# A change to a kernel

A Trainium2 kernel in raw Bass. Each change is traced through the code before it is run; then its result is given, and at the end why.

## The inputs

From the reference program:

~~~python
kernel_name = 'mk_flamingo_gated_d1_seqx_r4_1e13eb'
~~~

The reference program's inputs, by name, type and shape:

~~~text
x: float32 [2, 1024, 256]
ctx_1024: float32 [2, 77, 256]
g_xattn: float32 [1]
g_ffn: float32 [1]
L0_xattn_Wq: float32 [256, 512]
L0_xattn_Wk: float32 [256, 512]
L0_xattn_Wv: float32 [256, 512]
L0_xattn_Wo: float32 [512, 256]
L0_xattn_bo: float32 [256]
L0_ffn_w1: float32 [1024, 256]
L0_ffn_b1: float32 [1024]
L0_ffn_w2: float32 [256, 1024]
L0_ffn_b2: float32 [256]
~~~

## The kernel

This version passes the check below.

~~~python
from contextlib import ExitStack
import concourse.bass as bass
from concourse import mybir
ALU = mybir.AluOpType
ACT = mybir.ActivationFunctionType
AX = mybir.AxisListType
F32 = mybir.dt.float32
BF16 = mybir.dt.bfloat16
F32R = mybir.dt.float32r
P = 128
B, N, D = 2, 1024, 256
M = 77
H, HD = 8, 64
INNER = H * HD
F = 1024
DK = D // P
PAIRS = H // 2
HALF = H // 2 * M
HM = H * M
MP = 2 * M
MC = -(-(HM + 1) // P)
HMP = MC * P
FC = F // P
TB = N // P
GROUPS = TB
TILES = B * TB
SCALE = float(HD) ** -0.5
EPS = 1e-5
RND = 1.5 * 2.0 ** 23
QMAX, QMIN = 127.0, -128.0
AQ, WQ = 16.0, 64.0
OFF = 128.0
EARLY, LATE = 4, TILES - 2
WARM = (5, 2)
assert all(MP * j >= P * j and MP * (j + 1) <= P * (j + 2) for j in range(PAIRS))
WINDOW = 2 * P
BLOCK = WINDOW + MP - P
PARTS = ((0, 0), (0, 1), (1, 0))
def flamingo_kernel(nc, x, ctx_in, g_xattn, g_ffn, wq, wk, wv, wo, bo, w1, b1, w2, b2, out):
    x_v = x.rearrange("b (p t) d -> p b t d", p=P)
    out_v = out.rearrange("b (p t) d -> p b t d", p=P)
    with ExitStack() as stack:
        def sb(name, shape, dt=F32):
            return stack.enter_context(nc.sbuf_tensor(name, shape, dt))
        def ps(name, shape):
            return stack.enter_context(nc.psum_tensor(name, shape, F32))
        def sem(name):
            return stack.enter_context(nc.semaphore(name))
        x_sb = sb("x_sb", [P, B, TB, D])
        ctx_sb = sb("ctx_sb", [M, B, D])
        wq_sb = sb("wq_sb", [P, DK, INNER])
        wk_sb = sb("wk_sb", [P, DK, INNER])
        wv_sb = sb("wv_sb", [P, DK, INNER])
        wo_sb = sb("wo_sb", [P, PAIRS, D])
        w1_sb = sb("w1_sb", [P, FC, D])
        w2_sb = sb("w2_sb", [P, DK, F])
        bo_sb = sb("bo_sb", [1, D])
        g_sb = sb("g_sb", [1, 2])
        b1_sb = sb("b1_sb", [FC, P])
        b2_sb = sb("b2_sb", [1, D])
        ident = sb("ident", [P, P])
        ident_b = sb("ident_b", [P, P], BF16)
        ones_row = sb("ones_row", [1, P])
        bias_row_at = sb("bias_row_at", [1, P])
        neg_off = sb("neg_off", [P, 1], BF16)
        ones3 = sb("ones3", [3, P], BF16)
        warm = sb("warm", [P, 512], BF16)
        mhalf = sb("mhalf", [P, B, 2])
        ctxT = sb("ctxT", [P, DK, MP])
        wqT = sb("wqT", [P, PAIRS, D])
        kz = sb("kz", [P, B, PAIRS, MP])
        vz = sb("vz", [P, B, PAIRS * BLOCK])
        a_sb = sb("a_sb", [P, 2, DK, B, HM], F32R)
        u_sb = sb("u_sb", [P, 2, B * MC, D], F32R)
        w1q = sb("w1q", [P, FC, D], BF16)
        w2q = sb("w2q", [P, DK, F], BF16)
        w1T = sb("w1T", [P, DK, F], BF16)
        w2T = sb("w2T", [P, FC, D], BF16)
        b1z = sb("b1z", [P, FC])
        b1t = sb("b1t", [P, FC])
        b2t = sb("b2t", [1, D])
        b2r = sb("b2r", [1, D])
        b2parts = sb("b2parts", [1, 3, D], BF16)
        b2rows = sb("b2rows", [3, D], BF16)
        tg = sb("tg", [P, 2])
        st1 = sb("st1", [P, B, TB, 6])
        mv1 = sb("mv1", [P, B, TB, 2])
        nm1 = sb("nm1", [P, B, TB])
        nb1 = sb("nb1", [P, B, TB, 1])
        ve1 = sb("ve1", [P, B, TB])
        rstd1 = sb("rstd1", [P, B, TB, 1])
        xn = sb("xn", [P, 2, D])
        xT = sb("xT", [P, 2, 2, DK, P], F32R)
        mx = sb("mx", [P, 2, H])
        probs = sb("probs", [P, 2, HMP])
        den = sb("den", [P, 2, H])
        rden = sb("rden", [P, 2, H])
        pT = sb("pT", [P, 2, 2, HMP], F32R)
        pT_full = sb("pT_full", [P, HMP])
        st2 = sb("st2", [P, 2, 6])
        mv2 = sb("mv2", [P, 2, 2])
        ve2 = sb("ve2", [P, 2, 1])
        rstd2 = sb("rstd2", [P, 2, 1])
        nm2 = sb("nm2", [P, 2, 1])
        nb2 = sb("nb2", [P, 2, 1])
        yf = sb("yf", [P, 2, D])
        yi = sb("yi", [P, 2, D], BF16)
        x2T = sb("x2T", [P, GROUPS, DK, B, P], BF16)
        hid = sb("hid", [P, GROUPS, FC, B, P], BF16)
        sc_ps = ps("sc_ps", [P, 2, 512])
        tr_ps = ps("tr_ps", [P, 1024])
        h_ps = ps("h_ps", [P, 2, 512])
        of_ps = ps("of_ps", [P, 2, 512])
        o_ps, f_ps = of_ps[:, 0, :], of_ps[:, 1, :]
        pT_ps = tr_ps[:, 0:HMP]
        xT_ps = tr_ps[:, HMP:HMP + D]
        attn_ps = o_ps[:, 0:D]
        ffn_ps = f_ps[:, 0:D]
        x2T_ps = f_ps[:, D:D + D // 2].bitcast(BF16)
        sc_v = sc_ps[:, :, 0:HALF].rearrange("p a (h m) -> p a h m", m=M)
        vz_blocks = vz[:, :, :].rearrange("p b (j c) -> p b j c", c=BLOCK)
        kz_blocks = kz[:, :, :, :]
        def blocks_of(z, j, q):
            return z[HD * q:HD * q + HD, :, 2 * j:2 * j + 2, M * q:M * q + M].rearrange("p b c m -> p c b m")
        tr_banks = tr_ps[:, :].rearrange("p (a m) -> p a m", a=2)
        a_banks = [banks[:, :, 0:HALF] for banks in (sc_ps[:, :, :], tr_banks, h_ps[:, :, :], of_ps[:, :, :])]
        def a_of(n, part):
            return a_sb[:, part, n % 2, n // 2, :].rearrange("p (a m) -> p a m", a=2)
        u_banks = (tr_ps[:, 0:512], tr_ps[:, 512:1024], h_ps[:, 0, :], h_ps[:, 1, :], o_ps)
        def pair_bank(j, rows):
            return tr_ps[rows, 512 * j:512 * j + 2 * MP].rearrange("p (c b m) -> p c b m", c=2, b=B)
        x_in = [sem(f"x_in{j}") for j in range(4)]
        ctx_in_s = sem("ctx_in")
        wk_in, wq_in, wv_in, wo_in, w1_in, w2_in = (sem(n) for n in ("wk_in", "wq_in", "wv_in", "wo_in", "w1_in", "w2_in"))
        small_in = sem("small_in")
        b2rows_in = sem("b2rows_in")
        zeroed, consts = sem("zeroed"), sem("consts")
        dve_consts, warm_set = sem("dve_consts"), sem("warm_set")
        ctxT_psum, ctxT_ready = sem("ctxT_psum"), sem("ctxT_ready")
        small_psum, tg_ready = sem("small_psum"), sem("tg_ready")
        wqT_psum, wqT_ready = sem("wqT_psum"), sem("wqT_ready")
        k_psum, k01_ready, k23_ready = sem("k_psum"), sem("k01_ready"), sem("k23_ready")
        a_psum, a_ready = sem("a_psum"), sem("a_ready")
        v_psum, v_ready = sem("v_psum"), sem("v_ready")
        u_psum, u_ready = sem("u_psum"), sem("u_ready")
        b1_step, b2_step, b2_psum = sem("b1_step"), sem("b2_step"), sem("b2_psum")
        w1_step, w2_step = sem("w1_step"), sem("w2_step")
        wT_psum, wT_ready = sem("wT_psum"), sem("wT_ready")
        st1_done, mv1_ready, ve1_ready, rstd1_ready = sem("st1_done"), sem("mv1_ready"), sem("ve1_ready"), sem("rstd1_ready")
        pow1_done, pow2_done = sem("pow1_done"), sem("pow2_done")
        a_high, u_high = sem("a_high"), sem("u_high")
        pT_high, pT_copied, xT_high = sem("pT_high"), sem("pT_copied"), sem("xT_high")
        xn_ready, xT_psum, xT_ready = sem("xn_ready"), sem("xT_psum"), sem("xT_ready")
        scores_ready, max_ready, centered = sem("scores_ready"), sem("max_ready"), sem("centered")
        exp_done, den_ready, rden_ready, probs_ready = sem("exp_done"), sem("den_ready"), sem("rden_ready"), sem("probs_ready")
        pT_psum, pT_low, attn_psum, x1_ready = sem("pT_psum"), sem("pT_low"), sem("attn_psum"), sem("x1_ready")
        st2_done, mv2_ready, ve2_ready, rstd2_ready = sem("st2_done"), sem("mv2_ready"), sem("ve2_ready"), sem("rstd2_ready")
        yf_ready, yi_ready, x2T_psum, x2T_ready = sem("yf_ready"), sem("yi_ready"), sem("x2T_psum"), sem("x2T_ready")
        ffn_psum, result_ready = sem("ffn_psum"), sem("result_ready")
        hid_psum, hid_rounded, hid_ready = sem("hid_psum"), sem("hid_rounded"), sem("hid_ready")
        last_rounded = sem("last_rounded")
        stored = sem("stored")
        block = stack.enter_context(nc.Block())
        def pairs_of(c):
            return [j for j in range(PAIRS) if j in (c - 1, c)]
        def groups(eng, slot):
            for g in range(0, 3):
                for i in range(2):
                    slot(g, i)
            with eng.Fori(3, GROUPS - 1) as g:
                for i in range(2):
                    slot(g, i, steady=True)
            for i in range(2):
                slot(GROUPS - 1, i)
        def by_vector(g, i):
            return isinstance(g, int) and not EARLY <= 2 * g + i < LATE
        def live(g, i, lag, steady, tiles=TILES):
            return steady or 0 <= 2 * g + i - lag < tiles
        last_hidden = (h_ps[:, 0, :], h_ps[:, 1, :], tr_ps[:, 0:512], tr_ps[:, 512:1024])
        last_ffn = {TILES - 6: sc_ps[:, 0, 0:D], TILES - 4: o_ps[:, 0:D], TILES - 3: sc_ps[:, 0, 0:D], TILES - 2: o_ps[:, 0:D], TILES - 1: sc_ps[:, 1, 0:D]}
        @block.sync
        def _(sp):
            sp.dma_start(ctx_sb[:, :, :], ctx_in.rearrange("b m d -> m b d")).then_inc(ctx_in_s, 16)
            sp.dma_start(wk_sb[:, :, :], wk.rearrange("(c p) n -> p c n", p=P)).then_inc(wk_in, 16)
            for b in range(B):
                sp.dma_start(x_sb[:, b, 0:2, :], x_v[:, b, 0:2, :]).then_inc(x_in[0], 16)
            sp.dma_start(wq_sb[:, :, :], wq.rearrange("(c p) n -> p c n", p=P)).then_inc(wq_in, 16)
            sp.dma_start(g_sb[:, 0:1], g_xattn.rearrange("(a n) -> a n", a=1)).then_inc(small_in, 16)
            sp.dma_start(g_sb[:, 1:2], g_ffn.rearrange("(a n) -> a n", a=1)).then_inc(small_in, 16)
            sp.dma_start(bo_sb[:, :], bo.rearrange("(a n) -> a n", a=1)).then_inc(small_in, 16)
            sp.dma_start(b1_sb[:, :], b1.rearrange("(c p) -> c p", p=P)).then_inc(small_in, 16)
            sp.dma_start(b2_sb[:, :], b2.rearrange("(a n) -> a n", a=1)).then_inc(small_in, 16)
            for b in range(B):
                sp.dma_start(x_sb[:, b, 2:4, :], x_v[:, b, 2:4, :]).then_inc(x_in[1], 16)
            sp.dma_start(w1_sb[:, :, :], w1.rearrange("(c p) n -> p c n", p=P)).then_inc(w1_in, 16)
            sp.dma_start(wv_sb[:, :, :], wv.rearrange("(c p) n -> p c n", p=P)).then_inc(wv_in, 16)
            sp.dma_start(wo_sb[:, :, :], wo.rearrange("(c p) n -> p c n", p=P)).then_inc(wo_in, 16)
            for b in range(B):
                sp.dma_start(x_sb[:, b, 4:6, :], x_v[:, b, 4:6, :]).then_inc(x_in[2], 16)
            sp.dma_start(w2_sb[:, :, :], w2.rearrange("(c p) n -> p c n", p=P)).then_inc(w2_in, 16)
            for b in range(B):
                sp.dma_start(x_sb[:, b, 6:8, :], x_v[:, b, 6:8, :]).then_inc(x_in[3], 16)
            sp.wait_ge(b2_step, 9)
            for r in range(3):
                sp.dma_start(b2rows[r:r + 1, :], b2parts[:, r, :]).then_inc(b2rows_in, 16)
            with sp.Fori(0, GROUPS - 1) as g:
                sp.wait_ge(result_ready, 2 * g + 2)
                sp.dma_start(out_v[:, :, g, :], x_sb[:, :, g, :]).then_inc(stored, 16)
            for i in range(B):
                sp.wait_ge(result_ready, TILES - 1 + i)
                sp.dma_start(out_v[:, i, GROUPS - 1, :], x_sb[:, i, GROUPS - 1, :]).then_inc(stored, 16)
            sp.wait_ge(stored, 16 * (GROUPS + 1))
        @block.gpsimd
        def _(pool):
            nc.gpsimd.memset(ident[:, :], 0.0).then_inc(zeroed, 1)
            nc.gpsimd.memset(bias_row_at[:, :], 0.0).then_inc(zeroed, 1)
            pool.wait_ge(zeroed, 2)
            nc.gpsimd.affine_select(out=ident[:, :], in_=ident[:, :], compare_op=ALU.not_equal, fill=1.0, base=0,
                                    pattern=[[-1, P]], channel_multiplier=1).then_inc(consts, 1)
            at = HM - (MC - 1) * P
            nc.gpsimd.memset(bias_row_at[:, at:at + 1], 1.0).then_inc(consts, 1)
            nc.gpsimd.memset(ones_row[:, :], 1.0).then_inc(consts, 1)
            pool.wait_ge(consts, 3)
            nc.gpsimd.tensor_copy(ident_b[:, :], ident[:, :]).then_inc(consts, 1)
            nc.gpsimd.memset(kz[:, :, :, :], 0.0).then_inc(consts, 1)
            nc.gpsimd.memset(vz[:, :, :], 0.0).then_inc(consts, 1)
            nc.gpsimd.memset(mhalf[:, :, :], -0.5).then_inc(consts, 1)
            nc.gpsimd.memset(neg_off[:, :], -OFF).then_inc(consts, 1)
            nc.gpsimd.memset(ones3[:, :], 1.0).then_inc(consts, 1)
            pool.wait_ge(consts, 9)
            def rstd_first(j):
                t = slice(2 * j, 2 * j + 2)
                pool.wait_ge(mv1_ready, 4 * (j + 1))
                nc.gpsimd.tensor_scalar(ve1[:, :, t], mv1[:, :, t, 1], EPS, 1.0, ALU.add, ALU.mult).then_inc(ve1_ready, 1)
                nc.gpsimd.tensor_scalar(nm1[:, :, t], mv1[:, :, t, 0], -1.0, 1.0, ALU.mult, ALU.mult).then_inc(ve1_ready, 1)
                pool.wait_ge(ve1_ready, 2 * j + 2)
                nc.gpsimd.tensor_tensor(rstd1[:, :, t, 0], ve1[:, :, t], mhalf[:, :, :], ALU.pow).then_inc(pow1_done, 1)
                pool.wait_ge(pow1_done, j + 1)
                nc.gpsimd.tensor_tensor(nb1[:, :, t, 0], nm1[:, :, t], rstd1[:, :, t, 0], ALU.mult).then_inc(rstd1_ready, 1)
            def softmax_scale(g, i):
                pool.wait_ge(rden_ready, 2 * g + i + 1)
                v = probs[:, i, 0:HM].rearrange("p (h m) -> p h m", m=M)
                nc.gpsimd.tensor_tensor(v, v, rden[:, i, :].unsqueeze(2).to_broadcast([P, H, M]),
                                        ALU.mult).then_inc(probs_ready, 1)
            def rstd_second(g, i):
                pool.wait_ge(ve2_ready, 2 * g + i + 1)
                nc.gpsimd.tensor_tensor(rstd2[:, i, :], ve2[:, i, :], mhalf[:, 0, 0:1], ALU.pow).then_inc(pow2_done, 1)
                pool.wait_ge(pow2_done, 2 * g + i + 1)
                nc.gpsimd.tensor_tensor(nb2[:, i, :], nm2[:, i, :], rstd2[:, i, :], ALU.mult).then_inc(rstd2_ready, 1)
            def probsT_low(g, i):
                pool.wait_ge(pT_copied, 2 * g + i + 1)
                nc.gpsimd.tensor_tensor(pT[:, i, 1, :], pT_full[:, :], pT[:, i, 0, :].bitcast(F32), ALU.subtract).then_inc(pT_low, 1)
            def round_weights(w, step):
                nc.gpsimd.tensor_scalar(w, w, WQ, RND, ALU.mult, ALU.add).then_inc(step, 1)
                pool.wait_ge(step, 1)
                nc.gpsimd.tensor_scalar(w, w, 1.0, -RND, ALU.mult, ALU.add).then_inc(step, 1)
            def hidden_bias():
                pool.wait_ge(b1_step, 1)
                nc.gpsimd.tensor_scalar(b1t[:, :], b1t[:, :], WQ, RND, ALU.mult, ALU.add).then_inc(b1_step, 1)
                pool.wait_ge(b1_step, 2)
                nc.gpsimd.tensor_scalar(b1t[:, :], b1t[:, :], RND, QMAX, ALU.subtract, ALU.min).then_inc(b1_step, 1)
                pool.wait_ge(b1_step, 3)
                nc.gpsimd.tensor_scalar(b1t[:, :], b1t[:, :], QMIN, AQ / WQ, ALU.max, ALU.mult).then_inc(b1_step, 1)
                pool.wait_ge(b1_step, 4)
                nc.gpsimd.tensor_scalar(b1z[:, :], b1t[:, :], 1.0, OFF, ALU.mult, ALU.add).then_inc(b1_step, 1)
            def output_bias():
                nc.gpsimd.tensor_scalar(b2t[:, :], b2_sb[:, :], WQ, RND, ALU.mult, ALU.add).then_inc(b2_step, 1)
                pool.wait_ge(b2_step, 1)
                nc.gpsimd.tensor_scalar(b2t[:, :], b2t[:, :], RND, QMAX, ALU.subtract, ALU.min).then_inc(b2_step, 1)
                pool.wait_ge(b2_step, 2)
                nc.gpsimd.tensor_scalar(b2t[:, :], b2t[:, :], QMIN, 1.0 / WQ, ALU.max, ALU.mult).then_inc(b2_step, 1)
            def output_bias_part(part):
                step = 4 + 2 * part
                if part > 0:
                    pool.wait_ge(b2_step, step - 1)
                    rest = b2t if part == 1 else b2r
                    nc.gpsimd.tensor_tensor(b2r[:, :], rest[:, :], b2parts[:, part - 1, :], ALU.subtract).then_inc(b2_step, 1)
                pool.wait_ge(b2_step, step)
                nc.gpsimd.tensor_copy(b2parts[:, part, :], b2r[:, :] if part else b2t[:, :]).then_inc(b2_step, 1)
            rstd_first(0)
            pool.wait_ge(w1_in, 16)
            round_weights(w1_sb[:, :, :], w1_step)
            rstd_first(1)
            pool.wait_ge(w2_in, 16)
            round_weights(w2_sb[:, :, :], w2_step)
            softmax_scale(0, 0)
            softmax_scale(0, 1)
            rstd_first(2)
            hidden_bias()
            output_bias()
            def slot(g, i, steady=False):
                if live(g, i, 1, steady):
                    rstd_second(g - 1 + i, 1 - i)
                if not steady and 2 * g + i == 1:
                    rstd_first(3)
                if not steady and 2 * g + i == 3:
                    output_bias_part(1)
                if live(g, i, 0, steady) and not by_vector(g, i):
                    probsT_low(g, i)
                if live(g, i, -1, steady) and (steady or g + i > 0):
                    softmax_scale(g + i, 1 - i)
                if not steady and 2 * g + i == 2:
                    output_bias_part(0)
                if not steady and 2 * g + i == 3:
                    output_bias_part(2)
            groups(pool, slot)
            rstd_second(GROUPS - 1, 1)
        @block.scalar
        def _(act):
            def normalise_first(g, i):
                if isinstance(g, int) and g < GROUPS - 1:
                    act.wait_ge(rstd1_ready, min(g // 2 + 1, 4) if g < 3 else 4)
                if not isinstance(g, int) or g > 0:
                    act.wait_ge(xT_psum, 2 * g + i - 1)
                nc.scalar.activation(xn[:, i, :], x_sb[:, i, g, :], ACT.Identity, bias=nb1[:, i, g, :],
                                     scale=rstd1[:, i, g, :]).then_inc(xn_ready, 1)
            act.wait_ge(ctxT_psum, 1)
            nc.scalar.copy(ctxT[:, :, :].rearrange("p c n -> p (c n)"), sc_ps[:, 0, 0:DK * MP]).then_inc(ctxT_ready, 1)
            act.wait_ge(consts, 5)
            act.wait_ge(k_psum, 1)
            for q in range(2):
                rows = slice(HD * q, HD * q + HD)
                nc.scalar.copy(blocks_of(kz_blocks, 0, q), pair_bank(0, rows)).then_inc(k01_ready, 1)
            for j in range(2):
                act.wait_ge(wqT_psum, j + 1)
                nc.scalar.copy(wqT[:, 2 * j:2 * j + 2, :].rearrange("p c n -> p (c n)"), h_ps[:, j, :]).then_inc(wqT_ready, 1)
            normalise_first(0, 0)
            normalise_first(0, 1)
            for n in range(2 * B):
                if n == 2:
                    act.wait_ge(xT_psum, 2)
                    nc.scalar.copy(xT[:, :, 0, :, :].rearrange("p i c n -> p i (c n)"),
                                   o_ps[:, :].rearrange("p (i n) -> p i n", i=2)).then_inc(xT_high, 2)
                act.wait_ge(a_psum, n + 1)
                nc.scalar.copy(a_of(n, 0), a_banks[n]).then_inc(a_high, 1)
            act.wait_ge(consts, 9)
            for j in range(2):
                act.wait_ge(v_psum, j + 1)
                for q in range(2):
                    nc.scalar.copy(blocks_of(vz_blocks, j, q), pair_bank(j, slice(HD * q, HD * q + HD))).then_inc(v_ready, 1)
            def xT_copy(g, i):
                act.wait_ge(xT_psum, 2 * g + i + 1)
                nc.scalar.copy(xT[:, i, 0, :, :].rearrange("p c n -> p (c n)"), xT_ps).then_inc(xT_high, 1)
            def exponentials(g, i):
                act.wait_ge(centered, 2 * g + i + 1)
                nc.scalar.activation(probs[:, i, 0:HM], probs[:, i, 0:HM], ACT.Exp, scale=SCALE).then_inc(exp_done, 1)
            exponentials(0, 0)
            act.wait_ge(small_psum, 2)
            nc.scalar.activation(tg[:, :], f_ps[:, 0:2], ACT.Tanh).then_inc(tg_ready, 1)
            nc.scalar.copy(b1t[:, :], f_ps[:, 8:8 + FC]).then_inc(b1_step, 1)
            for n in range(B * MC // 2):
                if n == 1:
                    exponentials(0, 1)
                act.wait_ge(u_psum, n + 1)
                nc.scalar.copy(u_sb[:, 0, 2 * n:2 * n + 2, :].rearrange("p c n -> p (c n)"), u_banks[n]).then_inc(u_high, 1)
            def pT_copy(g, i):
                act.wait_ge(pT_psum, 2 * g + i + 1)
                nc.scalar.copy(pT[:, i, 0, :], pT_ps).then_inc(pT_high, 1)
                if not by_vector(g, i):
                    if not isinstance(g, int) or 2 * g + i > EARLY:
                        act.wait_ge(pT_low, 2 * g + i - EARLY)
                    nc.scalar.copy(pT_full[:, :], pT_ps).then_inc(pT_copied, 1)
            def normalise_second(g, i):
                T = 2 * g + i
                act.wait_ge(rstd2_ready, T + 1)
                if not isinstance(g, int) or g > 0:
                    act.wait_ge(yi_ready, T - 1)
                nc.scalar.activation(yf[:, i, :], x_sb[:, i, g, :], ACT.Identity, bias=nb2[:, i, 0:1],
                                     scale=rstd2[:, i, 0:1]).then_inc(yf_ready, 1)
            def hidden_round(g, half):
                for n in range(2):
                    act.wait_ge(hid_psum, 4 * g + 2 * half + n + 1)
                    for c in range(2):
                        chunk = 4 * half + 2 * n + c
                        ins = nc.scalar.activation(hid[:, g, chunk, :, :].rearrange("p b r -> p (b r)"),
                                                   h_ps[:, n, D * c:D * c + D], ACT.Identity,
                                                   bias=b1z[:, chunk:chunk + 1])
                    ins.then_inc(hid_rounded, 1)
            def weightsT_copy(n):
                act.wait_ge(wT_psum, n + 1)
                dst = (w1T, w1T, w2T, w2T)[n]
                dst = dst[:, :, :].rearrange("p a b -> p (a b)")[:, 1024 * (n % 2):1024 * (n % 2) + 1024]
                scale = (1 / WQ, 1 / WQ, 1 / (WQ * AQ), 1 / (WQ * AQ))[n]
                nc.scalar.activation(dst, h_ps[:, n % 2, :].bitcast(BF16), ACT.Copy, scale=scale).then_inc(wT_ready, 1)
            def slot(g, i, steady=False):
                if live(g, i, -2, steady):
                    normalise_first(g + 1, i)
                if live(g, i, 0, steady):
                    pT_copy(g, i)
                if live(g, i, 1, steady):
                    normalise_second(g - 1 + i, 1 - i)
                if live(g, i, -1, steady) and (steady or g + i > 0):
                    exponentials(g + i, 1 - i)
                if live(g, i, -2, steady):
                    xT_copy(g + 1, i)
                if live(g, i, 3, steady):
                    if not steady and g == 1:
                        act.wait_ge(b1_step, 5)
                    hidden_round(g - 2 + i, 1 - i)
                if not steady and g == 0:
                    weightsT_copy(2 * i)
                    weightsT_copy(2 * i + 1)
            groups(act, slot)
            last = GROUPS - 1
            hidden_round(last - 1, 1)
            normalise_second(last, 1)
            for half in range(2):
                act.wait_ge(hid_psum, 4 * last + 2 * half + 1)
                for c in range(2):
                    chunk = 4 * half + c
                    ins = nc.scalar.activation(hid[:, last, chunk, :, :].rearrange("p b r -> p (b r)"),
                                               last_hidden[2 * half][:, D * c:D * c + D], ACT.Identity,
                                               bias=b1z[:, chunk:chunk + 1])
                ins.then_inc(hid_rounded, 1)
        @block.vector
        def _(dve):
            nc.vector.memset(warm[:, :], 1.0).then_inc(warm_set, 1)
            nc.vector.memset(probs[:, :, HM:HM + 1], 1.0).then_inc(dve_consts, 1)
            nc.vector.memset(probs[:, :, HM + 1:HMP], 0.0).then_inc(dve_consts, 1)
            def stats_first(j):
                dve.wait_ge(x_in[j], 16 * B)
                for n in range(4):
                    b, t = n % 2, 2 * j + n // 2
                    nc.vector.bn_stats(st1[:, b, t, :], x_sb[:, b, t, :]).then_inc(st1_done, 1)
                for n in range(4):
                    b, t = n % 2, 2 * j + n // 2
                    dve.wait_ge(st1_done, 4 * j + n + 1)
                    nc.vector.bn_aggr(mv1[:, b, t, :], st1[:, b, t, :]).then_inc(mv1_ready, 1)
            def bound_weights(w, wq_out, step):
                dve.wait_ge(step, 2)
                nc.vector.tensor_scalar(wq_out, w, QMIN, QMAX, ALU.max, ALU.min).then_inc(step, 1)
            def center(g, i):
                T = 2 * g + i
                dve.wait_ge(scores_ready, T + 1)
                nc.vector.tensor_reduce(mx[:, i, :].rearrange("p (a h) -> p a h", a=2), sc_v, AX.X,
                                        ALU.max).then_inc(max_ready, 1)
                dve.wait_ge(max_ready, T + 1)
                if not isinstance(g, int) or g > 0:
                    dve.wait_ge(pT_psum, T - 1)
                nc.vector.tensor_tensor(probs[:, i, 0:HM].rearrange("p (a h m) -> p a h m", a=2, m=M), sc_v,
                                        mx[:, i, :].rearrange("p (a h) -> p a h", a=2).unsqueeze(3)
                                        .to_broadcast([P, 2, H // 2, M]), ALU.subtract).then_inc(centered, 1)
            stats_first(0)
            dve.wait_ge(consts, 5)
            dve.wait_ge(k_psum, 2)
            for q in range(2):
                nc.vector.tensor_copy(blocks_of(kz_blocks, 1, q), pair_bank(1, slice(HD * q, HD * q + HD))).then_inc(k23_ready, 1)
            stats_first(1)
            for n in range(2 * B):
                if n == 2:
                    dve.wait_ge(xT_high, 2)
                    nc.vector.tensor_tensor(xT[:, :, 1, :, :].rearrange("p i c n -> p i (c n)"),
                                            o_ps[:, :].rearrange("p (i n) -> p i n", i=2),
                                            xT[:, :, 0, :, :].rearrange("p i c n -> p i (c n)").bitcast(F32),
                                            ALU.subtract).then_inc(xT_ready, 2)
                if n == 3:
                    center(0, 0)
                dve.wait_ge(a_high, n + 1)
                nc.vector.tensor_tensor(a_of(n, 1), a_banks[n], a_of(n, 0).bitcast(F32), ALU.subtract).then_inc(a_ready, 1)
            def denominators(g, i):
                T = 2 * g + i
                dve.wait_ge(exp_done, T + 1)
                nc.vector.tensor_reduce(den[:, i, :], probs[:, i, 0:HM].rearrange("p (h m) -> p h m", m=M), AX.X,
                                        ALU.add).then_inc(den_ready, 1)
                dve.wait_ge(den_ready, T + 1)
                nc.vector.reciprocal(rden[:, i, :], den[:, i, :]).then_inc(rden_ready, 1)
            stats_first(2)
            denominators(0, 0)
            center(0, 1)
            for n in range(B * MC // 2):
                if n == 1:
                    denominators(0, 1)
                if n == 2:
                    bound_weights(w1_sb[:, :, :], w1q[:, :, :], w1_step)
                if n == 3:
                    stats_first(3)
                dve.wait_ge(u_high, n + 1)
                nc.vector.tensor_tensor(u_sb[:, 1, 2 * n:2 * n + 2, :].rearrange("p c n -> p (c n)"), u_banks[n],
                                        u_sb[:, 0, 2 * n:2 * n + 2, :].rearrange("p c n -> p (c n)").bitcast(F32),
                                        ALU.subtract).then_inc(u_ready, 1)
            def residual(g, i):
                dve.wait_ge(attn_psum, 2 * g + i + 1)
                nc.vector.scalar_tensor_tensor(out=x_sb[:, i, g, :], in0=attn_ps, scalar=tg[:, 0:1],
                                               in1=x_sb[:, i, g, :], op0=ALU.mult, op1=ALU.add).then_inc(x1_ready, 1)
            def stats_second(g, i):
                nc.vector.bn_stats(st2[:, i, :], x_sb[:, i, g, :]).then_inc(st2_done, 1)
            def variance_second(g, i):
                nc.vector.bn_aggr(mv2[:, i, :], st2[:, i, :]).then_inc(mv2_ready, 1)
                dve.wait_ge(mv2_ready, 2 * g + i + 1)
                nc.vector.tensor_scalar(ve2[:, i, :], mv2[:, i, 1:2], EPS, 1.0 / (AQ * AQ), ALU.add, ALU.mult)
                nc.vector.tensor_scalar(nm2[:, i, :], mv2[:, i, 0:1], -1.0, None, ALU.mult).then_inc(ve2_ready, 1)
            def round_second(g, i):
                T = 2 * g + i
                dve.wait_ge(yf_ready, T + 1)
                if not isinstance(g, int) or g > 0:
                    dve.wait_ge(x2T_psum, T - 1)
                nc.vector.tensor_scalar(yi[:, i, :], yf[:, i, :], RND, RND, ALU.add, ALU.subtract).then_inc(yi_ready, 1)
            def rowsT_low(g, i):
                dve.wait_ge(xT_high, 2 * g + i + 1)
                nc.vector.tensor_tensor(xT[:, i, 1, :, :].rearrange("p c n -> p (c n)"), xT_ps,
                                        xT[:, i, 0, :, :].rearrange("p c n -> p (c n)").bitcast(F32),
                                        ALU.subtract).then_inc(xT_ready, 1)
            def x2T_copy(g, i):
                dve.wait_ge(x2T_psum, 2 * g + i + 1)
                nc.vector.tensor_scalar(x2T[:, g, :, i, :], x2T_ps.rearrange("p (c r) -> p c r", c=DK), QMAX, QMIN,
                                        ALU.min, ALU.max).then_inc(x2T_ready, 1)
            def hidden_bound(g, half):
                dve.wait_ge(hid_rounded, 4 * g + 2 * half + 2)
                v = hid[:, g, 4 * half:4 * half + 4, :, :].rearrange("p c b r -> p (c b r)")
                nc.vector.tensor_scalar(v, v, OFF, OFF + QMAX, ALU.max, ALU.min).then_inc(hid_ready, 1)
            def result(g, i, src=None):
                dve.wait_ge(ffn_psum, 2 * g + i + 1)
                nc.vector.scalar_tensor_tensor(out=x_sb[:, i, g, :], in0=ffn_ps if src is None else src, scalar=tg[:, 1:2],
                                               in1=x_sb[:, i, g, :], op0=ALU.mult, op1=ALU.add).then_inc(result_ready, 1)
            def output_bias_offset():
                dve.wait_ge(b2_step, 3)
                dve.wait_ge(b2_psum, 1)
                nc.vector.tensor_tensor(b2t[:, :], h_ps[0:1, 0, 0:D], b2t[:, :], ALU.add).then_inc(b2_step, 1)
            def probsT_low(g, i):
                T = 2 * g + i
                dve.wait_ge(pT_high, T + 1)
                nc.vector.tensor_tensor(pT[:, i, 1, :], pT_ps, pT[:, i, 0, :].bitcast(F32), ALU.subtract).then_inc(pT_copied, 1)
            def slot(g, i, steady=False):
                last_tile = not steady and 2 * g + i == TILES - 1
                if last_tile:
                    hidden_bound(g - 2, i)
                if live(g, i, 1, steady):
                    residual(g - 1 + i, 1 - i)
                    dve.wait_ge(x1_ready, 2 * g + i)
                if live(g, i, 2, steady):
                    x2T_copy(g - 1, i)
                if live(g, i, 1, steady):
                    stats_second(g - 1 + i, 1 - i)
                    dve.wait_ge(st2_done, 2 * g + i)
                if live(g, i, 4, steady) and not last_tile:
                    hidden_bound(g - 2, i)
                if live(g, i, 1, steady):
                    variance_second(g - 1 + i, 1 - i)
                if live(g, i, -1, steady):
                    if steady or g + i > 0:
                        center(g + i, 1 - i)
                if live(g, i, 0, steady) and by_vector(g, i):
                    probsT_low(g, i)
                if not steady and 2 * g + i == LATE:
                    denominators(g, 1)
                if live(g, i, 1, steady):
                    round_second(g - 1 + i, 1 - i)
                if not steady and g + i == 0:
                    bound_weights(w2_sb[:, :, :], w2q[:, :, :], w2_step)
                if live(g, i, 5, steady):
                    result(g - 3 + i, 1 - i, last_ffn[TILES - 6] if last_tile else None)
                if live(g, i, -1, steady, LATE + 1) and (steady or g + i > 0):
                    denominators(g + i, 1 - i)
                if live(g, i, -2, steady):
                    rowsT_low(g + 1, i)
                if not steady and 2 * g + i == 2:
                    output_bias_offset()
            groups(dve, slot)
            last = GROUPS - 1
            residual(last, 1)
            dve.wait_ge(x1_ready, TILES)
            stats_second(last, 1)
            x2T_copy(last, 0)
            dve.wait_ge(st2_done, TILES)
            variance_second(last, 1)
            hidden_bound(last - 1, 0)
            result(last - 2, 1)
            hidden_bound(last - 1, 1)
            round_second(last, 1)
            x2T_copy(last, 1)
            result(last - 1, 0, last_ffn[TILES - 4])
            for half in range(2):
                dve.wait_ge(hid_psum, 4 * last + 2 * half + 2)
                for c in range(2):
                    chunk = 4 * half + 2 + c
                    ins = nc.vector.tensor_scalar(hid[:, last, chunk, :, :].rearrange("p b r -> p (b r)"),
                                                  last_hidden[2 * half + 1][:, D * c:D * c + D], b1z[:, chunk:chunk + 1],
                                                  None, ALU.add)
                ins.then_inc(last_rounded, 1)
                dve.wait_ge(last_rounded, half + 1)
                dve.wait_ge(hid_rounded, 4 * last + half + 1)
                v = hid[:, last, 4 * half:4 * half + 4, :, :].rearrange("p c b r -> p (c b r)")
                nc.vector.tensor_scalar(v, v, OFF, OFF + QMAX, ALU.max, ALU.min).then_inc(hid_ready, 1)
            for T in range(TILES - 3, TILES):
                result(T // 2, T % 2, last_ffn[T])
        @block.tensor
        def _(pe):
            def warm_up(times):
                for _ in range(times):
                    nc.tensor.matmul(f_ps[:, :], warm[:, 0:P], warm[:, :], start=True, stop=True)
            pe.wait_ge(warm_set, 1)
            warm_up(WARM[0])
            pe.wait_ge(consts, 4)
            pe.wait_ge(ctx_in_s, 16)
            for c in range(DK):
                for b in range(B):
                    ins = nc.tensor.transpose(sc_ps[:, 0, MP * c + M * b:MP * c + M * b + M],
                                              ctx_sb[:, b, P * c:P * c + P], ident[0:M, 0:M])
            ins.then_inc(ctxT_psum, 1)
            warm_up(WARM[1])
            pe.wait_ge(wk_in, 16)
            pe.wait_ge(ctxT_ready, 1)
            def keysT(w, done):
                for j in range(PAIRS):
                    at = 512 * (j // 2) + MP * (j % 2)
                    for c in range(DK):
                        ins = nc.tensor.matmul(tr_ps[:, at:at + MP], w[:, c, P * j:P * j + P], ctxT[:, c, :],
                                               start=(c == 0), stop=(c == DK - 1))
                    if j % 2:
                        ins.then_inc(done, 1)
            keysT(wk_sb, k_psum)
            pe.wait_ge(wq_in, 16)
            for j in range(PAIRS):
                for c in range(DK):
                    ins = nc.tensor.transpose(h_ps[:, j // 2, D * (j % 2) + P * c:D * (j % 2) + P * c + P],
                                              wq_sb[:, c, P * j:P * j + P], ident[:, :])
                if j % 2:
                    ins.then_inc(wqT_psum, 1)
            def rowsT(g, i):
                T = 2 * g + i
                pe.wait_ge(xn_ready, T + 1)
                pe.wait_ge(pT_copied, T - 1)
                for c in range(DK):
                    ins = nc.tensor.transpose(xT_ps[:, P * c:P * c + P], xn[:, i, P * c:P * c + P], ident[:, :])
                ins.then_inc(xT_psum, 1)
            def score_weights(n):
                b, c = n // 2, n % 2
                for j in range(PAIRS):
                    if n == 0 and j == 0:
                        pe.wait_ge(wqT_ready, 1)
                        pe.wait_ge(k01_ready, 2)
                    if n == 0 and j == 2:
                        pe.wait_ge(wqT_ready, 2)
                        pe.wait_ge(k23_ready, 2)
                    at = MP * (j % 2)
                    ins = nc.tensor.matmul(a_banks[n][:, j // 2, at:at + MP], wqT[:, j, P * c:P * c + P], kz[:, b, j, :],
                                           start=True, stop=True)
                ins.then_inc(a_psum, 1)
            score_weights(0)
            score_weights(1)
            for i in range(2):
                pe.wait_ge(xn_ready, i + 1)
                for c in range(DK):
                    ins = nc.tensor.transpose(o_ps[:, D * i + P * c:D * i + P * c + P], xn[:, i, P * c:P * c + P], ident[:, :])
                ins.then_inc(xT_psum, 1)
            score_weights(2)
            def scores(g, i):
                T = 2 * g + i
                pe.wait_ge(xT_high, T + 1)
                if not isinstance(g, int) or T > 0:
                    pe.wait_ge(centered, T)
                for p, q in PARTS:
                    if p == 1:
                        pe.wait_ge(xT_ready, T + 1)
                    for c in range(DK):
                        for a in range(2):
                            first, last = (c, p, q) == (0, *PARTS[0]), (c, p, q) == (DK - 1, *PARTS[-1])
                            ins = nc.tensor.matmul(sc_ps[:, a, 0:HALF], xT[:, i, p, c, :],
                                                   a_sb[:, q, c, i, HALF * a:HALF * a + HALF], start=first, stop=last)
                ins.then_inc(scores_ready, 1)
            pe.wait_ge(a_ready, 2)
            scores(0, 0)
            pe.wait_ge(xT_ready, 2)
            score_weights(3)
            pe.wait_ge(wv_in, 16)
            keysT(wv_sb, v_psum)
            pe.wait_ge(a_ready, 4)
            scores(0, 1)
            pe.wait_ge(small_in, 16 * 5)
            nc.tensor.matmul(f_ps[:, 0:2], ones_row[:, :], g_sb[:, :], start=True, stop=True).then_inc(small_psum, 1)
            nc.tensor.transpose(f_ps[:, 8:8 + FC], b1_sb[:, :], ident[0:FC, 0:FC]).then_inc(small_psum, 1)
            pe.wait_ge(wo_in, 16)
            pe.wait_ge(v_ready, 4)
            for n in range(B * MC):
                b, c = n // MC, n % MC
                dst = u_banks[n // 2][:, D * (n % 2):D * (n % 2) + D]
                js = pairs_of(c)
                for j in js:
                    ins = nc.tensor.matmul(dst, vz[:, b, WINDOW * j + P * (c - j):WINDOW * j + P * (c - j) + P], wo_sb[:, j, :],
                                           start=(j == js[0]), stop=(j == js[-1] and c < MC - 1))
                if c == MC - 1:
                    ins = nc.tensor.matmul(dst, bias_row_at[:, :], bo_sb[:, :], start=False, stop=True)
                if n % 2:
                    ins.then_inc(u_psum, 1)
            def probsT(g, i):
                T = 2 * g + i
                pe.wait_ge(probs_ready, T + 1)
                if not isinstance(g, int) or T > 0:
                    pe.wait_ge(pT_copied, T)
                else:
                    pe.wait_ge(u_ready, 2)
                pe.wait_ge(xT_ready, min(T + 2, TILES) if isinstance(g, int) else T + 2)
                for c in range(MC):
                    ins = nc.tensor.transpose(pT_ps[:, P * c:P * c + P], probs[:, i, P * c:P * c + P], ident[:, :])
                ins.then_inc(pT_psum, 1)
            def attend(g, i, between=None):
                T = 2 * g + i
                pe.wait_ge(pT_high, T + 1)
                if not isinstance(g, int) or T > 0:
                    pe.wait_ge(x1_ready, T)
                else:
                    pe.wait_ge(u_ready, B * MC // 2)
                for p, q in PARTS:
                    if p == 1:
                        if between is not None:
                            between()
                        if by_vector(g, i):
                            pe.wait_ge(pT_copied, T + 1)
                        else:
                            pe.wait_ge(pT_low, T + 1 - EARLY)
                    for c in range(MC):
                        first, last = (c, p, q) == (0, *PARTS[0]), (c, p, q) == (MC - 1, *PARTS[-1])
                        ins = nc.tensor.matmul(attn_ps, pT[:, i, p, P * c:P * c + P], u_sb[:, q, MC * i + c, :],
                                               start=first, stop=last)
                ins.then_inc(attn_psum, 1)
            def quantisedT(g, i):
                T = 2 * g + i
                pe.wait_ge(yi_ready, T + 1)
                if not isinstance(g, int) or T > 0:
                    pe.wait_ge(x2T_ready, T)
                if not isinstance(g, int) or T > 3:
                    pe.wait_ge(result_ready, T - 3)
                for c in range(DK):
                    ins = nc.tensor.transpose(x2T_ps[:, P * c:P * c + P], yi[:, i, P * c:P * c + P], ident_b[:, :])
                ins.then_inc(x2T_psum, 1)
            def hidden(g, half):
                pe.wait_ge(x2T_ready, 2 * g + 2)
                if isinstance(g, int) and g + half == 0:
                    pe.wait_ge(wT_ready, 4)
                    pe.wait_ge(b2_step, 4)
                for n in range(2):
                    if not isinstance(g, int) or g + half > 0:
                        pe.wait_ge(hid_rounded, 4 * g + 2 * half + n - 1)
                    for c in range(2):
                        chunk = 4 * half + 2 * n + c
                        for k in range(DK):
                            ins = nc.tensor.matmul(h_ps[:, n, D * c:D * c + D], w1T[:, k, P * chunk:P * chunk + P],
                                                   x2T[:, g, k, :, :].rearrange("p b r -> p (b r)"),
                                                   start=(k == 0), stop=(k == DK - 1))
                    ins.then_inc(hid_psum, 1)
            def ffn_half(g, i, half, dst):
                pe.wait_ge(hid_ready, 2 * g + half + 1)
                for c in range(FC // 2 * half, FC // 2 * (half + 1)):
                    nc.tensor.matmul(dst, hid[:, g, c, i, :], w2T[:, c, :], start=(c == 0), stop=False)
            def ffn_bias(dst):
                nc.tensor.matmul(dst, ones3[:, :], b2rows[:, :], start=False, stop=True).then_inc(ffn_psum, 1)
            def ffn_out(g, i, dst=ffn_ps):
                T = 2 * g + i
                if not isinstance(g, int) or 0 < T < TILES - 4 and T != TILES - 6:
                    pe.wait_ge(result_ready, T)
                    pe.wait_ge(x2T_ready, T + 4)
                if isinstance(g, int) and T == 0:
                    pe.wait_ge(x2T_ready, 4)
                    pe.wait_ge(b2rows_in, 16 * 3)
                ffn_half(g, i, 0, dst)
                ffn_half(g, i, 1, dst)
                ffn_bias(dst)
            def weights1T(k):
                pe.wait_ge(w1_step, 3)
                pe.wait_ge(u_ready, 3 + k)
                for c in range(FC):
                    ins = nc.tensor.transpose(h_ps[:, k, :].bitcast(BF16)[:, P * c:P * c + P],
                                              w1q[:, c, P * k:P * k + P], ident_b[:, :])
                ins.then_inc(wT_psum, 1)
            def weights2T():
                pe.wait_ge(w2_step, 3)
                for n in range(2):
                    pe.wait_ge(wT_ready, 1 + n)
                    for c in range(FC // 2):
                        for k in range(DK):
                            ins = nc.tensor.transpose(h_ps[:, n, :].bitcast(BF16)[:, D * c + P * k:D * c + P * k + P],
                                                      w2q[:, k, P * (4 * n + c):P * (4 * n + c) + P], ident_b[:, :])
                    ins.then_inc(wT_psum, 1)
            def output_offset():
                pe.wait_ge(wT_ready, 4)
                for c in range(FC):
                    ins = nc.tensor.matmul(h_ps[0:1, 0, 0:D], neg_off[:, :], w2T[:, c, :], start=(c == 0), stop=(c == FC - 1))
                ins.then_inc(b2_psum, 1)
            def slot(g, i, steady=False):
                if live(g, i, -1, steady) and (steady or g + i > 0):
                    scores(g + i, 1 - i)
                last_tile = not steady and 2 * g + i == TILES - 1
                if last_tile:
                    pe.wait_ge(centered, TILES)
                    ffn_out(g - 2, 0, last_ffn[TILES - 6])
                if live(g, i, 0, steady):
                    probsT(g, i)
                if not steady and g + i == 0:
                    weights1T(0)
                    weights1T(1)
                if not steady and g == 0 and i == 1:
                    weights2T()
                if not steady and 2 * g + i == 2:
                    output_offset()
                if live(g, i, 3, steady):
                    hidden(g - 2 + i, 1 - i)
                if live(g, i, 5, steady) and not last_tile:
                    ffn_out(g - 3 + i, 1 - i)
                if not steady and 2 * g + i < EARLY:
                    attend(g, i, between=lambda: rowsT(g + 1, i))
                else:
                    if live(g, i, -2, steady):
                        rowsT(g + 1, i)
                    if live(g, i, 0, steady):
                        attend(g, i)
                if live(g, i, 1, steady):
                    quantisedT(g - 1 + i, 1 - i)
            groups(pe, slot)
            hidden(GROUPS - 2, 1)
            ffn_out(GROUPS - 3, 1)
            pe.wait_ge(x1_ready, TILES)
            ffn_out(GROUPS - 2, 0, last_ffn[TILES - 4])
            quantisedT(GROUPS - 1, 1)
            pe.wait_ge(x2T_ready, TILES)
            for n, bank in enumerate(last_hidden):
                if n < 2:
                    pe.wait_ge(hid_rounded, 4 * (GROUPS - 1) - 1 + n)
                for c in range(2):
                    chunk = 2 * n + c
                    for k in range(DK):
                        ins = nc.tensor.matmul(bank[:, D * c:D * c + D], w1T[:, k, P * chunk:P * chunk + P],
                                               x2T[:, GROUPS - 1, k, :, :].rearrange("p b r -> p (b r)"),
                                               start=(k == 0), stop=(k == DK - 1))
                ins.then_inc(hid_psum, 1)
            ffn_out(GROUPS - 2, 1, last_ffn[TILES - 3])
            pe.wait_ge(result_ready, TILES - 3)
            for half in range(2):
                for i in range(B):
                    ffn_half(GROUPS - 1, i, half, last_ffn[TILES - 2 + i])
                    if half == 1:
                        ffn_bias(last_ffn[TILES - 2 + i])
_INS = ['x', 'ctx_1024', 'g_xattn', 'g_ffn', 'L0_xattn_Wq', 'L0_xattn_Wk', 'L0_xattn_Wv', 'L0_xattn_Wo', 'L0_xattn_bo',
        'L0_ffn_w1', 'L0_ffn_b1', 'L0_ffn_w2', 'L0_ffn_b2']
_OUTS = [((2, 1024, 256), 'float32')]
def kernel(**inputs):
    import numpy as _np
    import concourse.bacc as _bacc
    from concourse import mybir as _mybir
    from concourse.bass_utils import run_bass_kernel_spmd as _run
    nc = _bacc.Bacc("TRN2", target_bir_lowering=False, num_devices=1)
    arrays, args = {}, []
    for name in _INS:
        a = _np.ascontiguousarray(inputs[name])
        arrays[f"in_{name}_dram"] = a
        args.append(nc.dram_tensor(f"in_{name}_dram", a.shape, _mybir.dt.from_np(a.dtype), kind="ExternalInput").ap())
    for i, (shape, dtype) in enumerate(_OUTS):
        dt = _mybir.dt.from_np(_np.dtype(dtype))
        args.append(nc.dram_tensor(f"out_{i}_dram", shape, dt, kind="ExternalOutput").ap())
    flamingo_kernel(nc, *args)
    r = _run(nc, [arrays], core_ids=[0])
    got = tuple(r.results[0][f"out_{i}_dram"] for i in range(len(_OUTS)))
    return got[0]
~~~

## The check

Each version is built for the chip and then run in the instruction-level simulator with its race detector on. The run must end, and the outputs must be finite and agree with the reference within bounds. A version can fail by a data race, a semaphore race, a deadlock, NaN or inf, wrong values, a read of memory that it has not written, or a refusal by the build. The simulator fills memory that was never written with NaN and refuses most reads of bytes that still belong to an earlier tile.

## Change 1, to the kernel above

~~~diff
--- before.py
+++ after.py
@@ -30,7 +30,7 @@
 QMAX, QMIN = 127.0, -128.0
 AQ, WQ = 16.0, 64.0
 OFF = 128.0
-EARLY, LATE = 4, TILES - 2
+EARLY, LATE = 4, TILES - 1
 WARM = (5, 2)
 assert all(MP * j >= P * j and MP * (j + 1) <= P * (j + 2) for j in range(PAIRS))
 WINDOW = 2 * P
~~~

### Trace

1. The diff has one hunk. `EARLY, LATE = 4, TILES - 2` becomes `TILES - 1`, and with `TILES = 16` LATE goes from 14 to 15. LATE is read in three places: `by_vector` (which engine writes `pT[:, i, 1, :]`, plus `pT_full`, `pT_copied`, `pT_low`), the vector slot's `if not steady and 2 * g + i == LATE: denominators(g, 1)`, and `live(g, i, -1, steady, LATE + 1)`. The last two touch `den`, `rden`, `den_ready` and `rden_ready`.

2. `by_vector` is `not EARLY <= T < LATE`. Tile 14 moves from vector to the ACT and Pool path; tile 15 stays on vector. Tiles 4..14 now use Pool, eleven of them.
   ACT at tile 14 waits `pT_low >= 14 - 4 = 10`. Tiles 4..13 give exactly 10, so `pT_full` is free. ACT then copies and raises `pT_copied` to 15.
   Pool `probsT_low(7,0)` waits `pT_copied >= 15`, subtracts, and raises `pT_low` to 11. PE `attend(7,0)` waits `pT_low >= 15 - 4 = 11`. The counts agree.

3. Can the change of owner at tile 15 mix increments of `pT_copied`? PE `probsT(7,1)` waits `pT_copied >= 15` before its transposes. ACT copies after `pT_psum >= 16`, and vector waits `pT_high >= 16`. Vector's increment to 16 therefore follows ACT's 15. `attend(7,1)` waits `pT_copied >= 16`. Ordered.

4. Could slot 14 now form a cycle?
   Pool: `rstd_second(6,1)`, `probsT_low(7,0)`, `softmax_scale(7,1)`, the last needing `rden_ready >= 16`.
   Vector: `center(7,1)`, `round_second(6,1)`, result of tile 9, then denominators of tile 15.
   PE: `scores(7,1)`, `probsT(7,0)`, `hidden`, `ffn_out` of tile 9, `attend(7,0)`.
   None of the vector waits before the denominators needs softmax 15, because `yf_ready >= 14` rests on `rstd2_ready` 14 and `ffn_psum >= 10` rests on earlier hidden work. No cycle appears; this is the order of a steady slot.

5. Denominators, counted by hand. With LATE at 14, `live(..., 15)` admitted T+1 < 15, so the regular call ended with tile 14, and the special call at T=14 served tile 15. Each tile was served once.
   With LATE at 15, `live(..., 16)` admits T+1 < 16. At T=14 the regular call is `denominators(7, 1)`, tile 15. At T=15 the special test `2 * g + i == 15` also holds and calls `denominators(7, 1)` again. Tile 15 is served twice.

6. First call, in slot 14: `exp_done >= 16`, the reduce raises `den_ready` to 16, the wait for 16 orders it, and `reciprocal` raises `rden_ready` to 16. That call is sound.

7. Second call, in slot 15. Does it collide with Pool's `softmax_scale(7,1)`, which writes `probs[:, 1]` and reads `rden[:, 1]`? In this slot vector first runs `probsT_low(7,1)`, which waits `pT_high >= 16`. That follows `pT_psum` 16, which follows PE's `probs_ready >= 16`, which is Pool's completion. Pool's accesses are therefore finished. PE only reads `probs`. The old `reciprocal` read of `den` is also finished through `rden_ready` 16. These pairs close.

8. Inside the second call, `tensor_reduce(den[:, 1, :], ...)` would raise `den_ready` to 17, yet the next line is `dve.wait_ge(den_ready, T + 1)`, that is 16. The count is already 16 from slot 14, so the wait passes at once. `nc.vector.reciprocal(rden[:, i, :], den[:, i, :])` then reads the `den[:, 1, :]` that the reduce is still writing.
   Both are on vector with no other wait between them. The Trainium skill's VectorE page states that the drain does not make a same-engine read-after-write safe. Nothing orders this pair.

9. Do values suffer? `softmax_scale(7,1)` has already consumed the first `rden`, and nothing reads `rden` after it. Outputs would be unaffected, and the extra counts (`den_ready` 17, `rden_ready` 17) meet no later wait. The increments on each semaphore come from one queue, and the wait for 16 was already met by an ordered increment, so a semaphore race is less likely than the data race.

10. Weighing: the handover of tile 14 holds in its counts and order. The duplicated `denominators(7, 1)` leaves an unordered write and read of `den[:, 1, :]` on every schedule, because the stale threshold 16 cannot cover the second reduce. The forecast is a data race on `den`, reported by the detector although the numbers would come out right.

Verdict before the run: it fails with a data race (chance of passing: 6 in 100).

### Result

The version failed with a data race.

~~~text
RaceCondition: Single-core race (core 0)
READ(den) without proper synchronization with prior op WRITE(den) which is DVE instruction #259, but this READ is only synchronized with DVE instructions through #255.
Prior Instruction I-1080 : DVE TensorReduce wait:S[exp_done]>=16 out=[dt.float32@den_set+8:[[16, 128], [1, 8]]] in=[dt.float32@probs_set+640:[[1280, 128], [77, 8], [1, 77]]] op=AluOpType.add axis=AxisListType.X  update:S[den_ready]++1
Current Instruction I-1082 : DVE Reciprocal wait:S[den_ready]>=16 out=[dt.float32@rden_set+8:[[16, 128], [1, 8]]] in=[dt.float32@den_set+8:[[16, 128], [1, 8]]]  update:S[rden_ready]++1
~~~

## Trying a fix

Steps 5 and 8 found it: I-1080 and I-1082 are the second `denominators(7, 1)`, whose `den_ready>=16` slot 14 had already met. Tile 15 must be served once. Its regular call does that; the special call only duplicates it, after the scale, so that one goes.

~~~diff
--- before.py
+++ after.py
@@ -542,6 +542,4 @@
                 if live(g, i, 0, steady) and by_vector(g, i):
                     probsT_low(g, i)
-                if not steady and 2 * g + i == LATE:
-                    denominators(g, 1)
                 if live(g, i, 1, steady):
                     round_second(g - 1 + i, 1 - i)
~~~

With the special call gone, the limit `LATE + 1` gives 16, so the regular calls serve tiles up to 15 once each and `den_ready` and `rden_ready` end at 16. The new risk is a cycle in slot 14, since `softmax_scale(7,1)` now relies only on the later call, but the failing version already ran with that order. A fault in the tile 14 handover could still have been hidden; steps 2 and 3 find its counts sound, so a pass is likely. Chance of passing: 93 in 100.

The patched version passed the check.

The run confirms that the patch cures the fault and that tile 14 can stay on the ACT and Pool path; the patched version was not run on a chip. It gives up the early place before `round_second`. Testing `LATE - 1` and limiting `live` to `LATE`, untried, would keep it. The forecast's "serve tiles up to 15" is too wide: the slots serve 2 to 15. Its slot 14 order came with change 1, so is not new.

## Why change 1 failed

The rule is that a wait covers a write only if its threshold cannot be met before that write has completed. Here the wait for 16 would have had to be for 17, the count that the second reduce's own increment makes. The VectorE page of the Trainium skill supplies the other half: the drain does not make a same-engine read-after-write safe. In the passing kernel the two lines ran once per tile, so each threshold was fresh.

On a chip the pair is equally unordered, but Pool has already used `rden` for tile 15 and nothing reads it later, so by the code the output would be unharmed (chip not run).

The trace in hindsight. The forecast was right, and by the real cause, which steps 5 and 8 give. The failing run settles the choice left open in step 9 between a data race and a semaphore race. The patched version keeps LATE at 15 and passed, so the handover of tile 14 in steps 2 and 3 and the absence of a cycle in step 4 are borne out in the simulator. Step 9's claim that the values stay right with the duplicate call rests on the code alone: the first run stopped at the race, and the patched version has no such call.

To carry over. When a constant marks where a special call takes over from a regular one, list which tile each call serves at the old and new value; a tile served twice makes a wait threshold computed from the tile number already met.
